# A change to a kernel

A Trainium2 kernel in raw Bass. Each change is traced through the code before it is run; then its result is given, and at the end why.

## The inputs

From the reference program:

~~~python
kernel_name = 'mk_gnn_preln_d1_gnn_r16_8da1f6'
~~~

The reference program's inputs, by name, type and shape:

~~~text
x: float32 [6250, 64]
src: int32 [206250]
dst: int32 [206250]
edge_attr_64: float32 [206250, 64]
L0_gnn_enc_node_w: float32 [64, 64]
L0_gnn_enc_node_b: float32 [64]
L0_gnn_enc_edge_w: float32 [64, 64]
L0_gnn_enc_edge_b: float32 [64]
L0_gnn_ln_g: float32 [4, 64]
L0_gnn_ln_b: float32 [4, 64]
L0_gnn_mlp1_w: float32 [4, 64, 128]
L0_gnn_mlp1_b: float32 [4, 128]
L0_gnn_mlp_ln_g: float32 [4, 128]
L0_gnn_mlp_ln_b: float32 [4, 128]
L0_gnn_mlp2_w: float32 [4, 128, 64]
L0_gnn_mlp2_b: float32 [4, 64]
L0_gnn_t: float32 [4]
~~~

## The kernel

This version passes the check below. Parts that the changes do not touch are left out, as marked.

~~~python
import concourse.bass as bass
from concourse import mybir
from contextlib import ExitStack
N_NODES = 6250
N_EDGES = 206250
C = 64
BANK = 512
C2 = 2 * C
LAYERS = 4
P = 128
STREAMS = 4
LANES = 32
N = 256
W = 2 * N
BLOCKS = N // LANES
CHUNKS = 202
PAIRS = CHUNKS // 2
N2 = 2 * N
W2 = 2 * W
QUADS = CHUNKS // 4
SLOT_PAIRS = (QUADS + 1, QUADS)
assert CHUNKS % 4 == 2
QUARTER = CHUNKS * N
SHARE = -(-N_EDGES // STREAMS)
LAST_EDGE = SHARE - (CHUNKS - 1) * N - 1
LAST_BLOCKS = LAST_EDGE // LANES + 1
LAST = LAST_BLOCKS * LANES
assert 0 <= LAST_EDGE < N
EDGE_ROWS = STREAMS * QUARTER
COLS = EDGE_ROWS // P
assert COLS * P == EDGE_ROWS and EDGE_ROWS >= N_EDGES
RUN = N2 + 1
# ... lines 33 to 38 stand in the diff
GROUPS = TILES // GROUP
assert GROUPS * GROUP == TILES
WIDTHS = (4, 7, 7, 7, 7, 7, 6, 4)
NODE_GROUPS = len(WIDTHS)
FIRST = tuple(sum(WIDTHS[:i]) for i in range(NODE_GROUPS))
assert sum(WIDTHS) == TILES and max(WIDTHS) <= GROUP
FIND = 512
FIND_BLOCKS = EDGE_ROWS // FIND
SEEK = TILES + 2
# ... lines 48 to 55 left out
MARK_TILES = 2 * LANES
HEADS = 2 * LANES
# ... lines 58 to 62 left out
def build_program(nc, x, src, dst, dst_blocks, few, ids, attr, enc_w, edge_w, w1, w2, rows, columns, final_row, consts, out):
# ... lines 64 to 67 left out
    ds = bass.ds
# ... lines 69 to 71 left out
    marks_v = marks.rearrange("k (b j a i) -> a j k b i", b=2, j=LANES, a=P // LANES)
# ... lines 73 to 77 left out
    resets_v = resets.rearrange("(g q) n -> g (q n)", g=STREAMS).rearrange("g (m n) -> m g n", n=N2)
    tracks_v = tracks.rearrange("(a m p w) o -> m a p (w o)", a=TRACK_PARTS, m=PAIRS, w=TRACK)
    ctx = ExitStack()
    with ctx:
        def sb(name, shape, dt=f32):
            return ctx.enter_context(nc.sbuf_tensor(name, shape, dt))
        def sem(name):
            return ctx.enter_context(nc.semaphore(name))
# ... lines 86 to 129 left out
        gathered = [sb(f"gathered{u}", [P, W2]) for u in range(2)]
        edges = [sb(f"edges{u}", [P, EDGE_COLS]) for u in range(2)]
# ... lines 132 to 134 left out
        idx_all = sb("idx_all", [P, CHUNKS * BLOCKS], i32)
        idx_s = [sb(f"idx_s{u}", [P, 2 * BLOCKS], i32) for u in range(2)]
        reset_s = [edges[u][:, W2:EDGE_COLS].bitcast(bf16) for u in range(2)]
        track = [sb(f"track{u}", [P, TRACK]) for u in range(2)]
        message = [track[u][:, 0:2 * RUN] for u in range(2)]
        maxima = [track[u][:, 2 * RUN:4 * RUN] for u in range(2)]
        decay = [sb(f"decay{s}", [P, W]) for s in range(2)]
        run = [sb(f"run{s}", [P, 2 * W]) for s in range(2)]
        rows_out = [sb(f"rows_out{u}", [P, 2 * 2 * W]) for u in range(2)]
# ... lines 144 to 182 left out
        psum = ctx.enter_context(nc.psum_tensor("psum", [P, 8 * BANK], f32))
        logit = [psum[:, BANK * s:BANK * s + W] for s in range(2)]
        weight = [psum[:, BANK * (2 + s):BANK * (2 + s) + W] for s in range(2)]
        wmsg = psum[:, 4 * BANK:4 * BANK + W]
        made_ps = psum[:, 5 * BANK:5 * BANK + W]
        turned = [psum[:, BANK * (6 + s):BANK * (6 + s) + W] for s in range(2)]
# ... lines 189 to 200 left out
        lack_ps = conv_ps[0:ONES, C2:2 * C2]
        enc_ps = [conv_ps, psum[:, 4 * BANK:4 * BANK + GROUP * C]]
        const_in = sem("const_in")
        params_in = sem("params_in")
        x_in = sem("x_in")
        dst_in = sem("dst_in")
        seek_in = sem("seek_in")
        empty_out = sem("empty_out")
        attr_in = [sem(f"attr_in{s}") for s in range(2)]
# ... lines 210 to 215 stand in the diff
        columns_ready = sem("columns_ready")
        prepare_steps = sem("prepare_steps")
        mix_ready = sem("mix_ready")
        mixed = sem("mixed")
        weights_ready = sem("weights_ready")
        resets_made = sem("resets_made")
        resets_out = sem("resets_out")
        reset_in = [sem(f"reset_in{s}") for s in range(2)]
        product_done = sem("product_done")
        product_copied = sem("product_copied")
        product_out = [sem(f"product_out{u}") for u in range(2)]
        turn_done = sem("turn_done")
        summed = sem("summed")
        message_done = sem("message_done")
        logit_done = sem("logit_done")
        scanned = sem("scanned")
# ... lines 232 to 234 left out
        weighted = sem("weighted")
        accumulated = sem("accumulated")
        rows_ready = sem("rows_ready")
# ... lines 238 to 295 left out
        out_ready = sem("out_ready")
        out_stored = sem("out_stored")
        block = ctx.enter_context(nc.Block())
        def wait(eng, s, count):
            if not (isinstance(count, int) and count <= 0):
                eng.wait_ge(s, count)
        def hold(eng, passed, s, count):
            if not (isinstance(count, int) and count <= 0):
                eng.wait_ge(s, count)
# ... lines 305 to 324 stand in the diff
            return pairs[:, :].rearrange("p (t m) -> p t m", m=2)[:, :, 0]
        def halves(columns):
            return columns.rearrange("p (q w) -> p q w", q=2)
        def pairs_before(layer, j, u):
            return SLOT_PAIRS[u] * layer + j
        def table_stores(layer):
            return 16 * (GROUPS + NODE_GROUPS * layer)
        def all_layers(eng, body):
            body(0)
            with eng.Fori(1, LAYERS) as layer:
                body(layer)
# ... lines 336 to 343 left out
        def tiles(i, width):
            return slice(FIRST[i] * width, (FIRST[i] + WIDTHS[i]) * width)
        @block.sync
        def _(sp):
# ... lines 348 to 354 left out
            def load_resets(m, u):
                sp.dma_start(made_resets[u],
                             resets_v[m].unsqueeze(1).to_broadcast([STREAMS, LANES, N2])).then_inc(reset_in[u], 16)
# ... lines 358 to 361 left out
            def load_edges(m, u):
                sp.dma_start(edges[u][:, :], edge_rows[m]).then_inc(edges_in[u], 16)
# ... lines 364 to 371 left out
            sp.dma_start(columns_s[:, :], columns).then_inc(columns_in, 16)
# ... lines 373 to 386 left out
                store_products(u, 0, u)
            for u in range(2):
                sp.wait_ge(product_out[u], 16)
                load_edges(u, u)
                load_resets(2 + u, u)
            with sp.Fori(0, GROUPS) as g:
                sp.wait_ge(enc["z"], g + 1)
                sp.dma_start(table_v[:, ds(g * GROUP, GROUP), :],
                             tab[:, ds(g * GROUP * C, GROUP * C)].rearrange("p (t c) -> p t c", c=C)).then_inc(table_out, 16)
# ... lines 396 to 403 stand in the diff
                    after = u if known and m + 2 >= PAIRS else m + 2
                    if isinstance(layer, int):
                        if not known or m + 2 < PAIRS:
                            sp.wait_ge(product_out[u], 16 * (j + 2))
                        if not known or m + LEAD + 1 < PAIRS:
                            load_resets(m + LEAD + 1, u)
                        if not known or m + LEAD < PAIRS:
                            store_products(m + LEAD, j + 1 + u, 1 - u)
                        if not known or m + LEAD + 2 < PAIRS:
                            load_attr(m + LEAD + 2, 1 - u)
# ... lines 414 to 425 stand in the diff
                        for a in range(P // LANES):
                            for k in range(TARGETS):
                                sp.dma_start(marks_v[a, :, k], mark_turned[LANES * a:LANES * a + LANES, MARK_TILES * k:MARK_TILES * k + MARK_TILES]
                                             .rearrange("p (b i) -> p b i", i=LANES)).then_inc(marks_out, 16)
                pair_quads(sp, layer, pair, tail=LEAD + 2 if isinstance(layer, int) else 3)
                if isinstance(layer, int):
                    sp.wait_ge(marks_out, 16 * TARGETS * P // LANES)
                for i in range(NODE_GROUPS + 2):
                    if i < NODE_GROUPS:
                        wait(sp, hid_done, layer * NODE_GROUPS + i)
                        sp.dma_start(preT[MARKS:ONES, 0:WIDTHS[i] * P], marks[:, tiles(i, P)]).then_inc(marks_in, 16)
                    if i >= 2:
                        at = i - 2
                        sp.wait_ge(tab_ready, layer * NODE_GROUPS + at + 1)
                        sp.dma_start(table_v[:, FIRST[at]:FIRST[at] + WIDTHS[at], :],
                                     tab[:, tiles(at, C)].rearrange("p (t c) -> p t c", c=C)).then_inc(table_out, 16)
# ... lines 442 to 445 left out
            for u in range(2):
                sp.wait_ge(edges_in[u], 16 * (pairs_before(LAYERS, 0, u) + 1))
# ... lines 448 to 459 left out
            sp.wait_ge(resets_out, 16)
        @block.gpsimd
        def _(pool):
            for t in range(SEEK):
                hold(pool, pool_passed, block_found, t // GROUP + 1)
                if t >= GROUP:
                    hold(pool, pool_passed, *counts_until(t - GROUP))
                pool.indirect_dma_start(
                    found_rows[t % GROUP], None, dst_blocks,
# ... lines 469 to 486 stand in the diff
                if isinstance(layer, int):
                    pool.wait_ge(head_ready, 1)
                for i in range(4):
                    pool.indirect_dma_start(
                        head_parts[:, i:i + 1], None, tracks,
                        bass.IndirectOffsetOnAxis(ap=head_i[0:HEADS, i:i + 1], axis=0)).then_inc(heads_in, 16)
                for u in range(2):
                    hold(pool, pool_passed, rows_stored[u], 16 * SLOT_PAIRS[u] * (layer + 1))
                for i in range(2):
                    pool.indirect_dma_start(
                        head_rows[:, C2 * i:C2 * i + C2], None, state[0:EDGE_ROWS, :],
                        bass.IndirectOffsetOnAxis(ap=head_row_i[0:TARGETS, i:i + 1], axis=0)).then_inc(heads_in, 16)
                hold(pool, pool_passed, empty_out, 16)
                if isinstance(layer, int):
                    pool.wait_ge(end_ready, 1)
                for i in range(NODE_GROUPS):
                    if i >= 2:
                        hold(pool, pool_passed, pre_ready, layer * NODE_GROUPS + i - 1)
                    for tile in range(FIRST[i], FIRST[i] + WIDTHS[i]):
                        pool.indirect_dma_start(
                            ends[:, tile, :], None, state,
                            bass.IndirectOffsetOnAxis(ap=end_i[:, tile:tile + 1], axis=0)).then_inc(ends_part[i], 16)
            all_layers(pool, layer_body)
        @block.tensor
        def _(pe):
            def products(n, j, u, st):
                if st == 0:
                    pe.wait_ge(attr_in[u], 16 * (j + 1))
                wait(pe, product_copied, n)
                for q in range(2):
                    for half in range(2):
                        at, col = N2 * half + N * st, P * (2 * q + half)
                        last = pe.matmul(made_ps[:, N * q:N * q + N], edgew_s[:, col:col + P], attr_s[u][:, at:at + N],
# ... lines 520 to 559 left out
            def layer_body(layer):
                if isinstance(layer, int):
                    products(6, 1, 1, 0)
                    products(7, 1, 1, 1)
                    with pe.Fori(2, QUADS) as j:
                        for i in range(4):
                            products(4 * j + i, j, i // 2, i % 2)
                    for n in range(4 * QUADS, CHUNKS):
                        products(n, QUADS, 0, n % 2)
# ... lines 569 to 629 left out
        def _(act):
            def copy_products(u, st):
                act.activation(made_s[u][:, W * st:W * st + W], made_ps, ACT.Copy).then_inc(product_copied, 1)
# ... lines 633 to 638 left out
            def encode_norm(g):
                wait(act, enc["T"], g - 1)
                for i in range(GROUP):
                    t = g * GROUP + i
                    last = act.activation(pre[g % 2][:, C * i:C * i + C], x_s[:, C * t:C * t + C], ACT.Relu,
                                          bias=shift[:, t:t + 1], scale=rstd[:, t:t + 1])
                last.then_inc(enc["pre"], 1)
            def encode_copy(g):
                act.wait_ge(enc["T"], g + 1)
                wait(act, enc["mm"], g - 1)
                act.activation(encT[g % 2][0:C, :], encT_ps[g % 2], ACT.Copy).then_inc(enc["Tcopy"], 1)
            def encode_table(g):
                act.wait_ge(enc["mm"], g + 1)
                act.activation(tab[:, g * GROUP * C:(g + 1) * GROUP * C], enc_ps[g % 2], ACT.Copy).then_inc(enc["z"], 1)
# ... lines 653 to 677 left out
            for u in range(2):
                act.activation(idx_s[u][:, :], idx_all[:, 2 * BLOCKS * u:2 * BLOCKS * u + 2 * BLOCKS], ACT.Copy).then_inc(idx_ready, 1)
            for t in group_of(6):
                count_in_block(t)
            for n in range(4, 6):
                act.wait_ge(product_done, n + 1)
                act.wait_ge(product_out[0], 16)
                copy_products(0, n % 2)
# ... lines 686 to 735 stand in the diff
                    if isinstance(layer, int) and (not isinstance(k, int) or k + 2 * LEAD < CHUNKS):
                        if s == 0:
# ... lines 738 to 746 stand in the diff
                def copy_pre(i):
                    n = layer * NODE_GROUPS + i
                    act.wait_ge(preT_done, n + 1)
                    wait(act, hid_done, n)
                    act.activation(preT[0:C, 0:WIDTHS[i] * P], preT_ps[0:C, 0:WIDTHS[i] * P], ACT.Copy).then_inc(preT_copied, 1)
                def spread_hidden(i):
                    n = layer * NODE_GROUPS + i
                    act.wait_ge(hid_done, n + 1)
# ... lines 755 to 761 left out
                def scale_hidden(i):
# ... lines 763 to 765 left out
                    for j in range(WIDTHS[i]):
                        last = act.activation(norm[:, C2 * j:C2 * j + C2], hid_ps[:, C2 * j:C2 * j + C2], ACT.Copy,
                                              scale=rstd1[:, j:j + 1])
                    last.then_inc(norm_ready, 1)
                def relu_norm(i):
# ... lines 771 to 773 left out
                    act.activation(normT[:, 0:WIDTHS[i] * P], normT_ps[:, 0:WIDTHS[i] * P], ACT.Relu,
# ... lines 775 to 799 left out
        def _(v):
# ... lines 801 to 817 left out
            v.tensor_tensor(piece_bias[:, 4:6], piece_bias[:, 4:6], head_tmp[:, 0, :], ALU.mult).then_inc(seek_steps, 1)
            v.wait_ge(seek_steps, 5)
            v.tensor_scalar(piece_bias[:, :], piece_bias[:, :], BIG, -BIG, ALU.mult, ALU.add).then_inc(seek_steps, 1)
# ... lines 821 to 831 left out
            def count_in_blocks(group):
                for t in group:
# ... lines 834 to 836 left out
                    v.tensor_scalar(run[0][:, FIND * (done % 2):FIND * (done % 2) + FIND], found_rows[t % GROUP], seek[:, t:t + 1], 0.0, ALU.is_le, ALU.add,
                                    accum_out=found[:, 1, t:t + 1]).then_inc(counted, 1)
            def mark_resets():
# ... lines 840 to 845 left out
                v.tensor_scalar(resets_s[:, :], apart, -BIG, None, ALU.mult).then_inc(resets_made, 1)
                v.wait_ge(resets_made, 1)
            def prepare_mix(layer):
                v.tensor_scalar(t_col[:, :], columns_s[:, ds(layer * 6 + 4, 1)], 1.0, None, ALU.mult)
# ... lines 850 to 853 left out
            def prepare(layer):
                steps = 2 * layer
                v.memset(maxima[0][:, 0:1], -BIG)
                v.memset(maxima[0][:, RUN:RUN + 1], -BIG).then_inc(carry_ready, 1)
                hold(v, dve_passed, carry_ready, layer + 1)
                hold(v, dve_passed, params_in, 48 * (layer + 1))
                v.tensor_scalar(neg_beta[:, :], beta_row, -1.0, None, ALU.mult)
                v.tensor_scalar(mean_junk[:, 0:C], w2_s[:, 0:C], -1.0 / C, 0.0, ALU.mult, ALU.add, accum_out=neg_means[:, 0:1])
                v.tensor_scalar(mean_junk[:, C:C2], b2_row, -1.0 / C, 0.0, ALU.mult, ALU.add,
# ... lines 863 to 867 left out
                v.tensor_scalar(mean_junk[0:DEPTH, :], small_ps[0:DEPTH, 0:C2], -1.0 / C2, 0.0, ALU.mult, ALU.add,
# ... lines 869 to 886 left out
            v.scalar_tensor_tensor(shift[:, :], means(moments), -1.0, rstd[:, :], ALU.mult, ALU.mult).then_inc(enc["shift"], 1)
# ... lines 888 to 895 left out
            v.memset(run[1][:, :], 0.0).then_inc(set_up, 1)
# ... lines 897 to 906 left out
            for g in range(0, GROUPS, 2):
                signs = found[:, 1, GROUP * g:GROUP * g + GROUP]
                last = v.tensor_scalar(signs, signs, 0.5, FIND / 2.0, ALU.mult, ALU.add)
# ... lines 910 to 913 left out
            def find_ends():
                v.wait_ge(halves_ready, 2)
                upto_all = find_tmp[:, 0, :]
                upto, first, last_in, first_in, odd, even_at, odd_at, row, part, has = (find_tmp[:, i, 0:TILES] for i in range(10))
                v.scalar_tensor_tensor(upto_all, found[:, 0, :], float(FIND), found[:, 1, :], ALU.mult, ALU.add).then_inc(end_steps, 1)
                v.wait_ge(end_steps, 1)
                at, _, off, low, lane = (head_tmp[:, i, :] for i in range(5))
                v.tensor_scalar(at, upto_all[:, TILES:SEEK], q1, q3, ALU.max, ALU.min).then_inc(end_steps, 1)
                v.wait_ge(end_steps, 2)
                v.tensor_tensor(at, at, head_sign, ALU.mult).then_inc(end_steps, 1)
                v.wait_ge(end_steps, 3)
                v.tensor_tensor(at, at, head_off, ALU.add).then_inc(end_steps, 1)
                v.wait_ge(end_steps, 4)
                at_i, pair_i, low_i, lane_i, block_at = (head_place[:, i, :] for i in range(5))
                v.tensor_copy(at_i, at).then_inc(end_steps, 1)
                v.wait_ge(end_steps, 5)
                v.tensor_scalar(pair_i, at_i, 9, None, ALU.logical_shift_right)
                v.tensor_scalar(low_i, at_i, N2 - 1, None, ALU.bitwise_and)
                v.tensor_scalar(lane_i, at_i, LANES - 1, None, ALU.bitwise_and)
                v.tensor_scalar(block_at, at_i, 5, 2 * BLOCKS - 1, ALU.logical_shift_right, ALU.bitwise_and).then_inc(end_steps, 1)
                v.wait_ge(end_steps, 6)
                v.tensor_copy(at, pair_i)
                v.tensor_copy(low, low_i)
# ... lines 937 to 939 left out
                v.scalar_tensor_tensor(head_at[:, :], at[:, 0:1].to_broadcast([P, 4]), float(TRACK_ROWS * TRACK), head_base, ALU.mult, ALU.add)
                v.scalar_tensor_tensor(lane, lane, float(2 * BLOCKS), off, ALU.mult, ALU.add).then_inc(end_steps, 1)
                v.wait_ge(end_steps, 8)
                v.tensor_tensor(head_at[:, :], head_at[:, :], low[:, 0:1].to_broadcast([P, 4]), ALU.add)
                v.scalar_tensor_tensor(at, at, float(STREAMS * N2), lane, ALU.mult, ALU.add).then_inc(end_steps, 1)
                v.wait_ge(end_steps, 9)
                v.tensor_copy(head_i[:, :], head_at[:, :])
                v.tensor_tensor(at, at, head_row_base, ALU.add).then_inc(end_steps, 1)
                v.wait_ge(end_steps, 10)
                v.tensor_copy(head_row_i[:, :], at).then_inc(head_ready, 1)
                v.tensor_copy(has, shifted_s[:, TILES:2 * TILES]).then_inc(end_steps, 1)
                v.wait_ge(end_steps, 11)
                v.scalar_tensor_tensor(first, shifted_s[:, 0:TILES], float(FIND), has, ALU.mult, ALU.add)
# ... lines 953 to 956 left out
                v.tensor_scalar(first_in, first, q1, None, ALU.is_ge)
                v.tensor_tensor(has, upto, first, ALU.is_gt).then_inc(end_steps, 1)
# ... lines 959 to 961 left out
                v.scalar_tensor_tensor(first_in, first, q2, first_in, ALU.is_ge, ALU.add).then_inc(end_steps, 1)
                v.wait_ge(end_steps, 14)
                v.scalar_tensor_tensor(first_in, first, q3, first_in, ALU.is_ge, ALU.add)
                v.scalar_tensor_tensor(even_at, last_in, -float(SHARE), upto, ALU.mult, ALU.add)
                v.scalar_tensor_tensor(odd_at, last_in, float(SHARE), first, ALU.mult, ALU.subtract).then_inc(end_steps, 1)
# ... lines 967 to 969 left out
                v.scalar_tensor_tensor(odd_at, odd_at, float(SHARE), odd, ALU.add, ALU.mult).then_inc(end_steps, 1)
# ... lines 971 to 977 left out
                v.tensor_scalar(lane_i, at_i, LANES - 1, None, ALU.bitwise_and)
                v.tensor_scalar(block_at, at_i, 5, 2 * BLOCKS - 1, ALU.logical_shift_right, ALU.bitwise_and).then_inc(end_steps, 1)
# ... lines 980 to 984 left out
                v.scalar_tensor_tensor(row, odd, float(STREAMS * N2 // N2), last_in, ALU.mult, ALU.add)
                v.scalar_tensor_tensor(even_at, odd_at, float(2 * BLOCKS), even_at, ALU.mult, ALU.add)
                v.tensor_tensor(part, first_in, last_in, ALU.is_ge).then_inc(end_steps, 1)
                v.wait_ge(end_steps, 22)
                v.scalar_tensor_tensor(row, row, float(N2), even_at, ALU.mult, ALU.add)
                v.tensor_tensor(odd, first_in, last_in, ALU.is_lt).then_inc(end_steps, 1)
                v.wait_ge(end_steps, 23)
                v.tensor_tensor(odd, odd, has, ALU.mult)
                v.tensor_tensor(has, has, part, ALU.mult).then_inc(end_steps, 1)
                v.wait_ge(end_steps, 24)
                for k in range(TARGETS):
                    last = v.scalar_tensor_tensor(mark[:, MARK_TILES * k:MARK_TILES * k + TILES], first_in, float(k), odd,
                                                  ALU.is_equal, ALU.mult)
# ... lines 998 to 1000 left out
                v.scalar_tensor_tensor(row, row, -float(EMPTY_ROW), has, ALU.add, ALU.mult).then_inc(end_steps, 1)
                v.wait_ge(end_steps, 26)
                v.tensor_scalar(end_i[:, :], row, float(EMPTY_ROW), None, ALU.add).then_inc(end_ready, 1)
            def add_final():
                v.wait_ge(enc["pre"], GROUPS)
                v.tensor_tensor(x_s[:, :].rearrange("p (t c) -> p t c", c=C), x_s[:, :].rearrange("p (t c) -> p t c", c=C),
                                final_s[:, :].unsqueeze(1).to_broadcast([P, TILES, C]), ALU.add)
            def layer_body(layer):
# ... lines 1009 to 1080 stand in the diff
                    if at >= 2:
                        run_maxima(n - 2, *back(2))
                    turn_edges(n, j, i)
                    if at >= 4:
                        turn_sums(n - 4, *back(4))
                    if at >= 2:
                        differences(n - 2, back(2)[1], False)
                    if at >= 3:
                        weigh(n - 3, back(3)[1])
# ... lines 1090 to 1123 stand in the diff
                peak(CLOSE - 1)
                leave(CLOSE - 3)
                turn(CLOSE)
                sums(CLOSE - 2)
# ... lines 1128 to 1143 stand in the diff
                v.tensor_tensor(hv, hv, b2c_row[:, :].unsqueeze(1).to_broadcast([P, TILES, C]), ALU.add).then_inc(b2_added, 1)
                hold(v, dve_passed, heads_in, 96 * (layer + 1))
                v.scalar_tensor_tensor(head_m[:, :], head_parts[:, 0:2], t_col[0:HEADS, :], head_parts[:, 2:4], ALU.mult,
                                       ALU.max).then_inc(head_done, 1)
                v.wait_ge(tail_ps, layer + 1)
                def by_piece(columns):
                    return columns.rearrange("p (q g c) -> p g q c", q=2, c=LANES)
                def split(columns):
                    return columns.rearrange("p (g q c) -> p g q c", q=2, c=LANES)
                full = 4 * C
                v.tensor_tensor(split(merge_arg[:, 0:full]), by_piece(tails_ps[:, 0:2 * P]),
                                piece_bias[0:TARGETS, 0:4].unsqueeze(2).unsqueeze(3).to_broadcast([TARGETS, 4, 2, LANES]), ALU.add)
                v.tensor_tensor(split(merge_arg[:, full:6 * C]), by_piece(heads_ps),
                                piece_bias[0:TARGETS, 4:6].unsqueeze(2).unsqueeze(3).to_broadcast([TARGETS, 2, 2, LANES]),
# ... lines 1158 to 1165 left out
                for i in range(2):
                    v.tensor_tensor(split(merge_sum[:, PIECES * C * i:PIECES * C * i + full]),
                                    by_piece(tails_ps[:, 2 * P * (i + 1):2 * P * (i + 2)]), split(merge_arg[:, 0:full]), ALU.mult)
                last = v.tensor_tensor(merge_sum[:, :].rearrange("p (x k c) -> p x k c", x=2, c=C)[:, :, 4:6, :],
                                       head_rows[:, :].rearrange("p (k x c) -> p x k c", x=2, c=C),
                                       pieces[:, 4:6, :].unsqueeze(1).to_broadcast([TARGETS, 2, 2, C]), ALU.mult)
# ... lines 1172 to 1178 left out
                v.tensor_tensor(ratio[:, 0:C], merged[:, C:C2], ratio[:, C:C2], ALU.mult).then_inc(ratio_ready, 1)
# ... lines 1180 to 1196 left out
                def aggregate(i):
# ... lines 1198 to 1201 left out
                    v.tensor_tensor(q, rows[:, :, C:C2], q, ALU.mult).then_inc(quot_steps, 1)
# ... lines 1203 to 1209 left out
                def add_conv(i):
# ... lines 1211 to 1214 left out
                    v.tensor_tensor(quot_ps[:, 0:w * C].rearrange("p (t c) -> p t c", c=C),
                                    h[:, tiles(i, C)].rearrange("p (t c) -> p t c", c=C),
                                    gamma_ps.unsqueeze(1).to_broadcast([P, w, C]), ALU.mult).then_inc(weighed, 1)
# ... lines 1218 to 1220 left out
                def next_table(i):
# ... lines 1222 to 1226 left out
                    v.tensor_tensor(rows, rows, rstd2[:, 0:w].unsqueeze(2).to_broadcast([P, w, C]), ALU.mult).then_inc(scaled, 1)
# ... lines 1228 to 1243 left out
def kernel(**inputs):
# ... lines 1245 to 1259 left out
    at = [SHARE * i for i in range(STREAMS)]
    pieces = dst[[at[1] - 1, at[1], at[3] - 1, at[3], at[2] - 1, at[2]]]
    few = np.concatenate([dst[FIND - 1:-FIND:FIND], pieces])[None]
    ids = np.zeros((P, 3), np.int32)
    ids[:, 0:2] = dst[at[2]]
    ids[:LANES, 0] = dst[at[2] - 1]
    ids[:TARGETS, 2] = dst[[at[1] - 1, at[2], at[3]]]
# ... lines 1267 to 1269 left out
    windows = np.lib.stride_tricks.sliding_window_view(np.concatenate([dst, stream_end], axis=1), COLS + 1, axis=1)
    g = {k[len("L0_gnn_"):]: arr(k) for k in inputs if k.startswith("L0_gnn_")}
    wide = lambda a: np.broadcast_to(a[..., None, :], a.shape[:-1] + (P, a.shape[-1]))
    edge_w = np.zeros((2, C, 2, 2, STREAMS, LANES), np.float32)
    for i in range(2):
        for pair in range(2):
            edge_w[i, :, :, pair, 2 * pair + i, :] = g["enc_edge_w"].reshape(C, 2, LANES)
    lane = np.arange(P)
    first_head = lane < LANES
    both = lambda a, b: np.stack([a, b], axis=1)
# ... lines 1280 to 1282 left out
    consts = np.concatenate([
# ... lines 1284 to 1286 left out
        both(np.where(first_head, at[2] - 1, -at[2] - 1), full(-at[2] - 1)),
        both(full(N2), full(2 * N2)),
        (lane // TRACK_ROWS * PAIRS * TRACK_ROWS + lane % TRACK_ROWS)[:, None] * TRACK + RUN * np.arange(4)[None]],
        axis=1).astype(np.float32)
    following = lambda a: np.roll(a, -1, axis=0)
    incoming_beta = np.concatenate([np.zeros((1, C), np.float32), g["ln_b"][1:]])
    per_layer = lambda a: np.broadcast_to(a, (LAYERS, C))
    on_lanes = lambda a: np.tile(a.reshape(LAYERS, 2, LANES), (1, 1, STREAMS))
    on_channels = np.concatenate([incoming_beta, np.zeros((LAYERS, P - C), np.float32)], axis=1)
    columns = np.concatenate([
        on_lanes(incoming_beta), on_lanes(per_layer(g["enc_edge_b"])), wide(g["t"][:, None])[:, None, :, 0], on_channels[:, None]], axis=1)
    data = {
        "x": x.reshape(TILES, P, C).transpose(1, 0, 2).reshape(P, TILES * C),
        "src": src.reshape(STREAMS, CHUNKS, BLOCKS, LANES).transpose(0, 3, 1, 2).reshape(P, CHUNKS * BLOCKS),
# ... lines 1301 to 1304 left out
        "attr": attr.reshape(2, 2, PAIRS, N2, C).transpose(2, 1, 4, 0, 3).reshape(PAIRS, P, W2),
        "enc_w": np.concatenate([g["enc_node_w"], g["enc_node_b"][None]]),
        "edge_w": edge_w.reshape(P, 4 * P),
        "w1": np.concatenate([g["mlp1_w"], g["mlp1_b"][:, None]], axis=1),
        "w2": np.concatenate([g["mlp2_w"], g["mlp_ln_g"][:, :, None], g["mlp_ln_b"][:, :, None]], axis=2),
        "rows": np.concatenate([wide(following(g["ln_g"])), wide(following(g["ln_b"])), wide(g["mlp2_b"])], axis=2),
        "columns": columns.reshape(6 * LAYERS, P).T,
# ... lines 1312 to 1321 left out
~~~

## The check

Each version is built for the chip and then run in the instruction-level simulator with its race detector on. The run must end, and the outputs must be finite and agree with the reference within bounds. A version can fail by a data race, a semaphore race, a deadlock, NaN or inf, wrong values, a read of memory that it has not written, or a refusal by the build. The simulator fills memory that was never written with NaN and refuses most reads of bytes that still belong to an earlier tile.

## Change 1, to the kernel above

~~~diff
--- before.py
+++ after.py
@@ -33,6 +33,18 @@
 TRACK = 4 * RUN
 EDGE_COLS = W2 + N2 // 2
 CLOSE = CHUNKS - 9
+SPLIT = CHUNKS - 2
+HALF = N // 2
+STAGES = CHUNKS + 1
+def step_of(stage):
+    return stage if stage <= SPLIT else stage - 1
+def columns_of(stage):
+    if stage == SPLIT:
+        return 0, HALF
+    if stage == SPLIT + 1:
+        return HALF, N
+    return 0, LAST if stage == STAGES - 1 else N
+FULL = (0, N)
 LEAD = 3
 TILES = -(-N_NODES // P)
 GROUP = 7
@@ -210,6 +222,7 @@
         idx_in = sem("idx_in")
         idx_ready = sem("idx_ready")
         edges_in = [sem(f"edges_in{u}") for u in range(2)]
+        rows_late = sem("rows_late")
         rows_in = [sem(f"rows_in{i}") for i in range(4)]
         set_up = sem("set_up")
         made = sem("made")
@@ -305,20 +318,21 @@
                 eng.sem_inc(passed, 1)
         def chunk_quads(eng, layer, body, tail=2):
             for i in range(4):
-                body(layer * CHUNKS + i, i, 0, i, False)
+                body(layer * STAGES + i, i, 0, i, FULL)
             with eng.Fori(1, (CHUNKS - tail) // 4) as j:
                 for i in range(4):
-                    body(layer * CHUNKS + 4 * j + i, 4 * j + i, j, i, False)
-            for k in range(CHUNKS - tail, CHUNKS):
-                body(layer * CHUNKS + k, k, k // 4, k % 4, k == CHUNKS - 1)
+                    body(layer * STAGES + 4 * j + i, 4 * j + i, j, i, FULL)
+            for stage in range(CHUNKS - tail, STAGES):
+                k = step_of(stage)
+                body(layer * STAGES + stage, stage, k // 4, k % 4, columns_of(stage))
         def pair_quads(eng, layer, body, tail):
             for u in range(2):
-                body(layer * CHUNKS + 2 * u, u, 0, u)
+                body(layer * STAGES + 2 * u, u, 0, u)
             with eng.Fori(1, (PAIRS - tail) // 2) as j:
                 for u in range(2):
-                    body(layer * CHUNKS + 4 * j + 2 * u, 2 * j + u, j, u)
+                    body(layer * STAGES + 4 * j + 2 * u, 2 * j + u, j, u)
             for m in range(PAIRS - tail, PAIRS):
-                body(layer * CHUNKS + 2 * m, m, m // 2, m % 2)
+                body(layer * STAGES + 2 * m, m, m // 2, m % 2)
         def variances(pairs):
             return pairs[:, :].rearrange("p (t m) -> p t m", m=2)[:, :, 1]
         def means(pairs):
@@ -396,8 +410,8 @@
             store_products(2, 1, 0)
             load_attr(4, 0)
             def layer_body(layer):
-                def store_rows(n, m, u):
-                    sp.wait_ge(rows_ready, n + 2)
+                def store_rows(n, m, u, stages=2):
+                    sp.wait_ge(rows_ready, n + stages)
                     sp.dma_start(state_v[m], rows_out[u][:, :]).then_inc(rows_stored[u], 16)
                 def pair(n, m, j, u):
                     known = isinstance(j, int)
@@ -414,12 +428,13 @@
                     final = isinstance(m, int) and m == PAIRS - 1
                     if not (isinstance(m, int) and m == 0):
                         store_rows(n - 2, m - 1, 1 - u)
-                    sp.wait_ge(scanned, n + 2)
+                    stages = 3 if final else 2
+                    sp.wait_ge(scanned, n + stages)
                     if not final:
                         load_edges(after, u)
                     sp.dma_start(tracks_v[m], track[u][LANES:LANES + HEADS, :]).then_inc(track_stored[u], 16)
                     if final:
-                        store_rows(n, m, u)
+                        store_rows(n, m, u, stages)
                         load_edges(after, u)
                     if isinstance(layer, int) and isinstance(m, int) and m == 1:
                         sp.wait_ge(marks_ready, 1)
@@ -469,18 +484,18 @@
                     bass.IndirectOffsetOnAxis(ap=block_i[:, t:t + 1], axis=0)).then_inc(block_in[t % GROUP], 16)
             def layer_body(layer):
                 hold(pool, pool_passed, table_out, table_stores(layer))
-                def chunk(n, k, j, i, last):
+                def chunk(n, k, j, i, columns):
                     u, st = i // 2, i % 2
                     if st == 0:
                         hold(pool, pool_passed, idx_ready, PAIRS * layer + (2 if isinstance(k, int) and k == 0 else 2 * j + u + 1))
                     if not isinstance(k, int) or k >= 2:
                         hold(pool, pool_passed, turn_done, n - 1)
-                    for b in range(LAST_BLOCKS if last else BLOCKS):
+                    for b in range(columns[0] // LANES, columns[1] // LANES):
                         at = W * st + C * b
                         col = BLOCKS * st + b
                         pool.indirect_dma_start(
                             gathered[u][:, at:at + C], None, table,
-                            bass.IndirectOffsetOnAxis(ap=idx_s[u][:, col:col + 1], axis=0)).then_inc(rows_in[i], 16)
+                            bass.IndirectOffsetOnAxis(ap=idx_s[u][:, col:col + 1], axis=0)).then_inc(rows_late if columns[0] > 0 else rows_in[i], 16)
                 chunk_quads(pool, layer, chunk)
                 for u in range(2):
                     hold(pool, pool_passed, track_stored[u], 16 * SLOT_PAIRS[u] * (layer + 1))
@@ -686,50 +701,50 @@
             def layer_body(layer):
                 def copy_idx(m, u):
                     act.activation(idx_s[u][:, :], idx_all[:, ds(m * 2 * BLOCKS, 2 * BLOCKS)], ACT.Copy).then_inc(idx_ready, 1)
-                def messages(n, j, i, width=N):
-                    s, u, st = i % 2, i // 2, i % 2
+                def messages(n, j, i, columns=FULL):
+                    (low, high), s, u, st = columns, i % 2, i // 2, i % 2
                     act.wait_ge(summed, n + 1)
                     if st == 0:
                         wait(act, track_stored[u], 16 * pairs_before(layer, j, u))
                     for q in range(2):
                         at = RUN * q + N * st
-                        last = act.activation(message[u][:, at:at + width], turned[s][:, N * q:N * q + width], ACT.Relu,
+                        last = act.activation(message[u][:, at + low:at + high], turned[s][:, N * q + low:N * q + high], ACT.Relu,
                                               bias=bias_col[:, q:q + 1])
                     last.then_inc(message_done, 1)
-                def logits(n, i, width=N):
-                    s, u, st = i % 2, i // 2, i % 2
+                def logits(n, i, columns=FULL):
+                    (low, high), s, u, st = columns, i % 2, i // 2, i % 2
                     act.wait_ge(message_done, n + 1)
-                    act.activation(halves(logit[s])[:, :, 0:width], halves(message[u])[:, :, N * st:N * st + width], ACT.Copy,
+                    act.activation(halves(logit[s])[:, :, low:high], halves(message[u])[:, :, N * st + low:N * st + high], ACT.Copy,
                                    scale=t_col[:, :]).then_inc(logit_done, 1)
-                def clip(n, i, width=N):
-                    s = i % 2
-                    source, down_by, up_by = (halves(a)[:, :, 0:width] for a in (logit[s], decay[s][:, :], weight[s]))
+                def clip(n, i, columns=FULL):
+                    (low, high), s = columns, i % 2
+                    source, down_by, up_by = (halves(a)[:, :, low:high] for a in (logit[s], decay[s][:, :], weight[s]))
                     act.wait_ge(diff_done, n + 1)
                     act.activation(down_by, source, ACT.Relu, scale=-1.0)
                     act.activation(up_by, source, ACT.Relu).then_inc(relu_done, 1)
-                def exponents(n, i, width=N):
-                    s = i % 2
-                    down_by, up_by = (halves(a)[:, :, 0:width] for a in (decay[s][:, :], weight[s]))
+                def exponents(n, i, columns=FULL):
+                    (low, high), s = columns, i % 2
+                    down_by, up_by = (halves(a)[:, :, low:high] for a in (decay[s][:, :], weight[s]))
                     act.wait_ge(relu_done, n + 1)
                     act.activation(down_by, down_by, ACT.Exp, scale=-1.0)
                     act.activation(up_by, up_by, ACT.Exp, scale=-1.0).then_inc(exps_done, 1)
-                def chunk(n, k, j, i, last):
+                def chunk(n, k, j, i, columns):
                     s, u = i % 2, i // 2
                     begun = not isinstance(k, int) or k >= 2
                     if isinstance(k, int) and k >= CLOSE:
                         if k == CLOSE:
                             clip(n - 2, i)
                             exponents(n - 2, i)
-                        clip(n - 1, (i + 3) % 4)
-                        exponents(n - 1, (i + 3) % 4)
-                        messages(n, j, i, LAST if last else N)
+                        clip(n - 1, step_of(k - 1) % 4, columns_of(k - 1))
+                        exponents(n - 1, step_of(k - 1) % 4, columns_of(k - 1))
+                        messages(n, j, i, columns)
                     else:
                         if begun:
                             clip(n - 2, i)
                         messages(n, j, i)
                         if begun:
                             exponents(n - 2, i)
-                    logits(n, i, LAST if last else N)
+                    logits(n, i, columns)
                     if s == 1:
                         following = 2 * j + u + 2
                         copy_idx(u if isinstance(j, int) and following >= PAIRS else following, u)
@@ -738,9 +753,9 @@
                             act.wait_ge(product_out[1 - u], 16 * (j + 1 + u))
                         act.wait_ge(product_done, n + 2 * LEAD + 1)
                         copy_products(1 - u, s)
-                    if last:
-                        clip(n, i, LAST)
-                        exponents(n, i, LAST)
+                    if isinstance(k, int) and k == STAGES - 1:
+                        clip(n, i, columns)
+                        exponents(n, i, columns)
                 chunk_quads(act, layer, chunk, tail=CHUNKS - CLOSE + 1)
                 act.wait_ge(merge_args, layer + 1)
                 act.activation(merge_arg[:, :], merge_arg[:, :], ACT.Exp).then_inc(merge_exps, 1)
@@ -1009,72 +1024,75 @@
                 if not isinstance(layer, int):
                     prepare_mix(layer)
                     prepare(layer)
-                def rows_landed(layer, j, i):
-                    if i != (CHUNKS - 1) % 4:
-                        return 16 * BLOCKS * (pairs_before(layer, j, i // 2) + 1)
-                    now = BLOCKS * QUADS + LAST_BLOCKS if isinstance(j, int) and j == QUADS else BLOCKS * (j + 1)
-                    return 16 * (BLOCKS * QUADS + LAST_BLOCKS) * layer + 16 * now
-                def turn_edges(n, j, i, blocks=BLOCKS):
-                    s, u, st = i % 2, i // 2, i % 2
-                    v.wait_ge(rows_in[i], rows_landed(layer, j, i))
-                    v.transpose(turned[s].rearrange("p (q b e) -> p b q e", q=2, e=LANES)[:, 0:blocks],
-                                gathered[u][:, W * st:W * st + C * blocks]).then_inc(turn_done, 1)
-                def add_products(n, j, i, width=N):
-                    s, u, st = i % 2, i // 2, i % 2
+                def rows_landed(layer, j, i, high):
+                    end = (HALF // LANES, LAST_BLOCKS, 0, 0)[i]
+                    return 16 * (BLOCKS * QUADS + end) * layer + 16 * (BLOCKS * j + high // LANES)
+                def turn_edges(n, j, i, columns=FULL):
+                    (low, high), s, u, st = columns, i % 2, i // 2, i % 2
+                    first, end = low // LANES, high // LANES
+                    if low > 0:
+                        v.wait_ge(rows_late, 16 * (HALF // LANES) * (layer + 1))
+                    else:
+                        v.wait_ge(rows_in[i], rows_landed(layer, j, i, high))
+                    v.transpose(turned[s].rearrange("p (q b e) -> p b q e", q=2, e=LANES)[:, first:end],
+                                gathered[u][:, W * st + C * first:W * st + C * end]).then_inc(turn_done, 1)
+                def add_products(n, j, i, columns=FULL):
+                    (low, high), s, u, st = columns, i % 2, i // 2, i % 2
                     if st == 0:
                         v.wait_ge(edges_in[u], 16 * (pairs_before(layer, j, u) + 1))
                     v.wait_ge(turn_done, n + 1)
-                    sums = halves(turned[s])[:, :, 0:width]
-                    v.tensor_tensor(sums, sums, halves(edges[u][:, W * st:W * st + W])[:, :, 0:width], ALU.add).then_inc(summed, 1)
-                def run_maxima(n, j, i, width=N):
-                    s, u, st = i % 2, i // 2, i % 2
+                    sums = halves(turned[s])[:, :, low:high]
+                    v.tensor_tensor(sums, sums, halves(edges[u][:, W * st:W * st + W])[:, :, low:high], ALU.add).then_inc(summed, 1)
+                def run_maxima(n, j, i, columns=FULL):
+                    (low, high), s, u, st = columns, i % 2, i // 2, i % 2
                     v.wait_ge(logit_done, n + 1)
-                    carried = maxima[u] if st == 1 or (i == 0 and isinstance(j, int) and j == 0) else maxima[1 - u]
-                    carry_at = N if st == 1 else (0 if carried is maxima[u] else N2)
+                    carried = maxima[u] if st == 1 or low > 0 or (i == 0 and isinstance(j, int) and j == 0) else maxima[1 - u]
+                    carry_at = N * st + low if carried is maxima[u] else N2
                     if carried is not maxima[u]:
                         v.tensor_copy(halves(maxima[u])[:, :, 0], halves(carried)[:, :, N2])
                     for q in range(2):
                         at = RUN * q + N * st + 1
-                        last = v.tensor_tensor_scan(maxima[u][:, at:at + width], logit[s][:, N * q:N * q + width],
-                                                    reset_s[u][:, N * st:N * st + width],
+                        last = v.tensor_tensor_scan(maxima[u][:, at + low:at + high], logit[s][:, N * q + low:N * q + high],
+                                                    reset_s[u][:, N * st + low:N * st + high],
                                                     carried[:, RUN * q + carry_at:RUN * q + carry_at + 1], ALU.max, ALU.add)
                     last.then_inc(scanned, 1)
-                def differences(n, i, last, width=N):
-                    s = i % 2
+                def differences(n, i, last, columns=FULL):
+                    (low, high), s = columns, i % 2
                     u, st = i // 2, i % 2
-                    before = halves(maxima[u])[:, :, N * st:N * st + width]
-                    logits = halves(logit[s])[:, :, 0:width]
+                    before = halves(maxima[u])[:, :, N * st + low:N * st + high]
+                    logits = halves(logit[s])[:, :, low:high]
                     v.wait_ge(scanned, n + 1)
                     if last:
                         v.tensor_tensor(tails[:, 0:2], logits[:, :, LAST_EDGE], before[:, :, LAST_EDGE], ALU.max).then_inc(tail_steps, 1)
                         v.wait_ge(tail_steps, layer + 1)
                     v.tensor_tensor(logits, before, logits, ALU.subtract).then_inc(diff_done, 1)
-                def weigh(n, i, width=N):
-                    s, u, st = i % 2, i // 2, i % 2
+                def weigh(n, i, columns=FULL):
+                    (low, high), s, u, st = columns, i % 2, i // 2, i % 2
                     v.wait_ge(exps_done, n + 1)
-                    v.tensor_tensor(halves(wmsg)[:, :, 0:width], halves(message[u])[:, :, N * st:N * st + width],
-                                    halves(weight[s])[:, :, 0:width], ALU.mult).then_inc(weighted, 1)
-                def run_sums(n, i, first, width=N):
-                    s = i % 2
+                    v.tensor_tensor(halves(wmsg)[:, :, low:high], halves(message[u])[:, :, N * st + low:N * st + high],
+                                    halves(weight[s])[:, :, low:high], ALU.mult).then_inc(weighted, 1)
+                def run_sums(n, i, first, columns=FULL):
+                    (low, high), s = columns, i % 2
+                    carry = run[s][:, low - 1:] if low > 0 else run[1 - s][:, N - 1:]
                     if first:
                         wait(v, accumulated, n)
                     for q in range(2):
-                        v.tensor_tensor_scan(run[s][:, N * q:N * q + width], decay[s][:, N * q:N * q + width],
-                                             weight[s][:, N * q:N * q + width],
-                                             run[1 - s][:, N * q + N - 1:N * q + N], ALU.mult, ALU.add)
+                        v.tensor_tensor_scan(run[s][:, N * q + low:N * q + high], decay[s][:, N * q + low:N * q + high],
+                                             weight[s][:, N * q + low:N * q + high],
+                                             carry[:, N * q:N * q + 1], ALU.mult, ALU.add)
                     v.wait_ge(weighted, n + 1)
                     for q in range(2):
-                        last = v.tensor_tensor_scan(run[s][:, W + N * q:W + N * q + width], decay[s][:, N * q:N * q + width],
-                                                    wmsg[:, N * q:N * q + width], run[1 - s][:, W + N * q + N - 1:W + N * q + N],
+                        last = v.tensor_tensor_scan(run[s][:, W + N * q + low:W + N * q + high], decay[s][:, N * q + low:N * q + high],
+                                                    wmsg[:, N * q + low:N * q + high], carry[:, W + N * q:W + N * q + 1],
                                                     ALU.mult, ALU.add)
                     last.then_inc(accumulated, 1)
-                def turn_sums(n, j, i, blocks=BLOCKS):
-                    s, u, st = i % 2, i // 2, i % 2
+                def turn_sums(n, j, i, columns=FULL):
+                    (low, high), s, u, st = columns, i % 2, i // 2, i % 2
                     v.wait_ge(accumulated, n + 1)
                     if st == 0:
                         wait(v, rows_stored[u], 16 * pairs_before(layer, j, u))
-                    v.transpose(rows_out[u][:, 2 * W * st:2 * W * st + 2 * W].rearrange("p (b x c) -> p x b c", x=4, c=LANES)[:, :, 0:blocks],
-                                run[s][:, :].rearrange("p (x w) -> p x w", x=4)[:, :, 0:LANES * blocks]).then_inc(rows_ready, 1)
+                    v.transpose(rows_out[u][:, 2 * W * st:2 * W * st + 2 * W].rearrange("p (b x c) -> p x b c", x=4, c=LANES)[:, :, low // LANES:high // LANES],
+                                run[s][:, :].rearrange("p (x w) -> p x w", x=4)[:, :, low:high]).then_inc(rows_ready, 1)
                 def chunk(n, k, j, i):
                     at = k if isinstance(k, int) else CHUNKS
                     back = lambda d: (j if i >= d else j - 1, (i - d) % 4)
@@ -1090,34 +1108,34 @@
                     add_products(n, j, i)
                     if at >= 3:
                         run_sums(n - 3, back(3)[1], at == 3)
-                def here(k):
-                    return layer * CHUNKS + k, k // 4, k % 4
-                def width(k):
-                    return LAST if k == CHUNKS - 1 else N
-                def turn(k):
-                    turn_edges(*here(k), width(k) // LANES)
-                def add(k):
-                    add_products(*here(k), width(k))
-                def peak(k):
-                    run_maxima(*here(k), width(k))
-                    differences(layer * CHUNKS + k, k % 4, k == CHUNKS - 1, width(k))
-                def sums(k):
-                    n = layer * CHUNKS + k
+                def here(stage):
+                    k = step_of(stage)
+                    return layer * STAGES + stage, k // 4, k % 4
+                def turn(stage):
+                    turn_edges(*here(stage), columns_of(stage))
+                def add(stage):
+                    add_products(*here(stage), columns_of(stage))
+                def peak(stage):
+                    n, j, i = here(stage)
+                    run_maxima(n, j, i, columns_of(stage))
+                    differences(n, i, stage == STAGES - 1, columns_of(stage))
+                def sums(stage):
+                    n, j, i = here(stage)
                     v.wait_ge(accumulated, n)
-                    weigh(n, k % 4, width(k))
-                    run_sums(n, k % 4, False, width(k))
-                def leave(k):
-                    turn_sums(*here(k), width(k) // LANES)
+                    weigh(n, i, columns_of(stage))
+                    run_sums(n, i, False, columns_of(stage))
+                def leave(stage):
+                    turn_sums(*here(stage), columns_of(stage))
                 for i in range(4):
-                    chunk(layer * CHUNKS + i, i, 0, i)
+                    chunk(layer * STAGES + i, i, 0, i)
                 if isinstance(layer, int):
                     find_ends()
                     add_final()
                 with v.Fori(1, (CLOSE - 1) // 4) as j:
                     for i in range(4):
-                        chunk(layer * CHUNKS + 4 * j + i, 4 * j + i, j, i)
+                        chunk(layer * STAGES + 4 * j + i, 4 * j + i, j, i)
                 k = CLOSE - 1
-                chunk(layer * CHUNKS + k, k, k // 4, k % 4)
+                chunk(layer * STAGES + k, k, k // 4, k % 4)
                 sums(k - 2)
                 leave(k - 3)
                 peak(CLOSE - 2)
@@ -1128,16 +1146,16 @@
                 add(CLOSE)
                 sums(CLOSE - 1)
                 leave(CLOSE - 2)
-                for k in range(CLOSE + 1, CHUNKS):
+                for k in range(CLOSE + 1, STAGES):
                     peak(k - 1)
                     leave(k - 2)
                     turn(k)
                     add(k)
                     sums(k - 1)
-                peak(CHUNKS - 1)
-                leave(CHUNKS - 2)
-                sums(CHUNKS - 1)
-                leave(CHUNKS - 1)
+                peak(STAGES - 1)
+                leave(STAGES - 2)
+                sums(STAGES - 1)
+                leave(STAGES - 1)
                 sums_end = run[1][:, :].rearrange("p (x w) -> p x w", w=N)[:, :, LAST_EDGE]
                 v.tensor_copy(tails[:, 2:6], sums_end).then_inc(tail_ready, 1)
                 hv = h[:, :].rearrange("p (t c) -> p t c", c=C)
~~~

### Trace

1. Hunks in order.
- Constants: SPLIT=200, HALF=128, STAGES=203, `step_of`, `columns_of`, `FULL`.
- New semaphore `rows_late`.
- `chunk_quads` and `pair_quads` number stages as `layer * STAGES`; the tail runs through stage 202 and passes columns.
- SP: `store_rows` takes `stages`; the final pair waits for three stages on `scanned` and `rows_ready`.
- Pool: gathers a block range and uses `rows_late` when columns[0] > 0.
- ACT: messages, logits, clip and exponents take (low, high) over turned, logit, weight, decay and message.
- DVE: new `rows_landed`, column ranges in every function, new carries in `run_maxima` and `run_sums`, and closing loops over stages.

2. Numbers. SHARE=51563, 201*256=51456, LAST_EDGE=106, LAST_BLOCKS=4, LAST=128. `return 0, LAST if stage == STAGES - 1 else N` parses as (0, LAST or N). Stage 200 is step 200, columns 0..128. Stage 201 is step 200, columns 128..256. Stage 202 is step 201, columns 0..128. All of 200..202 use u=0. s is 0, 0, 1 and comes from i, so an odd STAGES does not disturb parity in later layers.

3. Do the loops cover every stage? Pool: four first stages, Fori(1, 50) covers 4..199, then 200, 201, 202. ACT has tail=10: Fori(1, 48) covers 4..191, then 192..202. DVE: 0..3, 4..191, 192, the CLOSE block, then 194..202, and the last peak/sums/leave on 202. Each DVE and ACT stage semaphore therefore gets 203 increments per layer, matching the `layer * STAGES` base.

4. Gather counts. `rows_in[0]` gets 50*8+4=404 DMAs per layer; the formula gives 404*layer and 400+128//32=404 at j=50. `rows_in[1]` also gets 404 through LAST_BLOCKS. `rows_in[2]` and `[3]` get 400, with end 0. A middle trip, j=20, i=2, gives 160+8=168, right. `rows_late` gets four DMAs of 16, and the wait is `16 * (HALF // LANES) * (layer + 1)`, i.e. 64, 128, and so on. Each wait asks for every increment issued on that semaphore so far. The stage-204-like overlap does not arise, since the next use is a layer later.

5. Can Pool overwrite gathered data? Stage 201 writes gathered[0] columns 256..512 after `turn_done` >= base+200; their last reader was step 196. Stage 200's transpose reads 0..256, disjoint. Stage 202 writes 512..768, last read by step 197. `idx_s[0]` is rewritten only in ACT's stage 202 (s==1), after `summed` for stage 202. DVE had turned stages 200 and 201 by then, so all their gathers had landed. ACT still makes 101 index copies per layer; stage 201's repeated hold asks for 101*layer+101, already reached.

6. Does adjacent use of s=0 create a PSUM collision? The Trainium skill's PSUM page makes DVE and ACT access to one bank and quadrant a collision even at disjoint columns, so each bank is followed.
- Bank 6 (turned[0]): DVE's turn(201) follows peak(200), which waits `logit_done` of 200; ACT's logits(200) waits `message_done` of 200. So messages(200) has finished reading. ACT's messages(201) waits `summed` of 201.
- Bank 0 (logit[0]): peak(200) ends in `diff_done`, awaited by clip(200); logits(201) is later on ACT. Meanwhile DVE is in turn, add and sums(200), on banks 6, 2 and 4. peak(201) waits `logit_done` of 201, after clip(200) on ACT.
- Bank 2 (weight[0]): DVE's run_sums(200) reads it, and clip(201) writes it.

7. The last pair needs care: is run_sums(200) complete when clip(201) starts? No wait on `accumulated` of 200 stands before differences(201); leave(200) comes after it. But clip(201) waits `diff_done` >= base+202, from an instruction issued after run_sums(200) on the same Vector queue. The DVE page says the next operation does not start until the pipe drains, but that one that is not held starts earlier; stale same-engine reads concern visibility to a nearby successor. differences(201) also waits `scanned` for a scan issued after run_sums(200). That puts two completed steps between them. The passing four-scan groups, which signal only on their last scan, rest on the same ordering. Bytes of decay[0] and weight[0] are disjoint besides. In stage 202, turned, logit and weight are in banks 7, 1 and 3, against DVE's work on 2 and 4.

8. Is the maxima carry right? Stage 200 carries from maxima[1] column 512 and copies it to column 0. Stage 201 has low=128, so `carried` is maxima[0], and `carry_at = N * st + low` = 128. Element 127 was stored at 0+1+127=128. That write is behind differences(200)'s `scanned` wait. Stage 202 has st=1 and carry_at=256, written by stage 201 as its last element. The `before` slice 128..256 includes column 128 from stage 200. Correct.

9. And the sums carry? Stage 201: `run[s][:, low - 1:]`, then [N*q] gives columns 127 and 383, and [W+N*q] gives 639 and 895, the ends of stage 200's four scans. `v.wait_ge(accumulated, n)` makes them visible. Stage 202 takes run[0] at 255, 511, 767 and 1023, written by stage 201, again behind the wait. The largest index is 1023 in a 1024-wide tensor. wmsg is rewritten only after the same wait.

10. Turn-out: leave(200) writes blocks 0..4 and leave(201) blocks 4..8 of rows_out[0]; shapes are 4x128 in and 4x4x32 out. The final `store_rows` waits `rows_ready` >= base+203. For m=99 it waits base+200, stages 198 and 199, right. The track store and edge reload for pair 100 wait `scanned` >= base+203, so stages 201 and 202 have read edges[0], reset_s[0] and message[0]. LAST_EDGE is read at stage 202, low 0, and the sums tail from run[1] written there.

11. Deadlock? ACT stage 201 waits diff 200 (DVE has logits 200), then summed 201 (DVE turn waits `rows_late`; Pool needs only turn 199), then DVE sums(200) waits exps 200, already issued. Stage 202 repeats this one later. ACT's product copies keep k<196 and their counts in layer 0.

12. Operands: DVE tensor operations still have at most one PSUM tensor input in `differences` and `weigh`, starts are element aligned, and no SBUF is added. One semaphore is added; the full count is not printed. Left-out lines may hold other uses of CHUNKS as a stage count; no printed one remains.

13. Weighing: every count, carry and slot agrees. The riskiest new access is clip(201) on weight[0]'s bank after run_sums(200); `act.wait_ge(diff_done, n + 1)` closes it through the Vector queue's order. The remaining doubt is unseen lines. The forecast is a pass.

Verdict before the run: it passes the check (chance of passing: 88 in 100).

### Result

The version passed the check. It also gave the right result on a Trainium2 chip.

## Why change 1 passed

A near version failed with a semaphore race:

~~~text
SemaphoreRace: DVE (I-4877) waits for semaphore $112 rows_in0 >= 6464, which can be met by Pool (I-1118) (incremented it to 6416), Pool (I-1121) (incremented it to 6432), Pool (I-1124) (incremented it to 6448), Pool (I-1127) (incremented it to 6464) and also by Pool (I-1134) (incremented it to 6480), Pool (I-1137) (incremented it to 6496), Pool (I-1140) (incremented it to 6512), Pool (I-1143) (incremented it to 6528): on hardware the wait may pass after either.
~~~

From that version to this one:

~~~diff
--- before.py
+++ after.py
@@ -223,4 +223,5 @@
         idx_ready = sem("idx_ready")
         edges_in = [sem(f"edges_in{u}") for u in range(2)]
+        rows_late = sem("rows_late")
         rows_in = [sem(f"rows_in{i}") for i in range(4)]
         set_up = sem("set_up")
@@ -495,5 +496,5 @@
                         pool.indirect_dma_start(
                             gathered[u][:, at:at + C], None, table,
-                            bass.IndirectOffsetOnAxis(ap=idx_s[u][:, col:col + 1], axis=0)).then_inc(rows_in[i], 16)
+                            bass.IndirectOffsetOnAxis(ap=idx_s[u][:, col:col + 1], axis=0)).then_inc(rows_late if columns[0] > 0 else rows_in[i], 16)
                 chunk_quads(pool, layer, chunk)
                 for u in range(2):
@@ -1025,12 +1026,13 @@
                     prepare(layer)
                 def rows_landed(layer, j, i, high):
-                    if i != (CHUNKS - 1) % 4:
-                        return 16 * BLOCKS * pairs_before(layer, j, i // 2) + 16 * high // LANES
-                    now = BLOCKS * QUADS + LAST_BLOCKS if isinstance(j, int) and j == QUADS else BLOCKS * (j + 1)
-                    return 16 * (BLOCKS * QUADS + LAST_BLOCKS) * layer + 16 * now
+                    end = (HALF // LANES, LAST_BLOCKS, 0, 0)[i]
+                    return 16 * (BLOCKS * QUADS + end) * layer + 16 * (BLOCKS * j + high // LANES)
                 def turn_edges(n, j, i, columns=FULL):
                     (low, high), s, u, st = columns, i % 2, i // 2, i % 2
                     first, end = low // LANES, high // LANES
-                    v.wait_ge(rows_in[i], rows_landed(layer, j, i, high))
+                    if low > 0:
+                        v.wait_ge(rows_late, 16 * (HALF // LANES) * (layer + 1))
+                    else:
+                        v.wait_ge(rows_in[i], rows_landed(layer, j, i, high))
                     v.transpose(turned[s].rearrange("p (q b e) -> p b q e", q=2, e=LANES)[:, first:end],
                                 gathered[u][:, W * st + C * first:W * st + C * end]).then_inc(turn_done, 1)
~~~

The easiest place to break is step 200, now gathered in two stages on one index, i = 0. Before stage 201 Pool repeats an `idx_ready` hold that is already met and waits for `turn_done` at `n - 1`, which is stage 199's turn, so its four gathers can be in flight together with stage 200's four.

The near version put both on `rows_in[i]`. In layer 0, `rows_in0` then ran from 6400 through 6416..6464 (stage 200) and 6480..6528 (stage 201). The message shows the wait for 6464 being met by either group. The DMA page of the Trainium skill gives the reason: completions are not ordered, and two DMAs in flight on one semaphore can fill each other's count.

Here `rows_late if columns[0] > 0 else rows_in[i]` separates them. `rows_in[0]` receives 404 increments of 16 per layer, so 6464 is layer 0's full total. `rows_late` receives 64 per layer, and its wait asks for `16 * (HALF // LANES) * (layer + 1)`, again everything issued so far. At the other stages of the same index from stage 4 on, the `turn_done` hold falls after the earlier gathers' turn. Stage 202 uses `rows_in[1]`, last used by step 197, already turned.

The trace in hindsight. The forecast was right. Step 4 decided it: 404 increments on `rows_in[0]`, four on `rows_late`, and "Each wait asks for every increment issued on that semaphore so far". It did not say that stages 200 and 201 gather at the same time, which is why a separate semaphore is needed, and step 13 ranked clip(201) as the riskiest access instead. One clause of step 10 is false: `scanned` >= base+203 does not show that stage 202 has read message[0], because `weigh` reads it after that scan. This does no harm, since the track store only reads `track[0]` and the final edge reload writes `edges[0]`. Steps 6 and 7, on PSUM banks and on clip(201) after run_sums(200), are not contradicted by the clean check or by the right result on the chip. Step 12's doubts about left-out uses of `CHUNKS` and the semaphore count are settled by the passing build and check.

To carry over. When a gather stage is split so that both parts can be in flight, check that each wait's count equals everything issued so far on its semaphore, or that every increment it leaves out is ordered after the wait or after the increments it counts; otherwise the parts need separate semaphores.
